# A change to a kernel

A Trainium2 kernel in raw Bass. Each change is traced through the code before it is run; then its result is given, and at the end why.

## The reference

~~~python
import numpy as np
import jax
import jax.numpy as jnp
def _softmax(x, axis=-1):
    return jax.nn.softmax(x, axis=axis)
def _gelu(x):
    return jax.nn.gelu(x, approximate=True)
def _silu(x):
    return jax.nn.silu(x)
def _sigmoid(x):
    return jax.nn.sigmoid(x)
def _layernorm(x, axis=-1, eps=1e-05):
    m = jnp.mean(x, axis=axis, keepdims=True)
    v = jnp.var(x, axis=axis, keepdims=True)
    return (x - m) / jnp.sqrt(v + eps)
def _scatter_add(tgt, idx, src, axis=0):
    return tgt.at[idx].add(src)
def _segment_sum(src, seg, n):
    return jax.ops.segment_sum(src, seg, n)
kernel_name = 'mk_rec_standalone_d1_rec_r8_4c93f6'
def setup_inputs(seed: int=0):
    np.random.seed(seed)
    _w = jnp.asarray
    def _rec_inputs():
        import jax
        import jax.numpy as jnp
        _rk = jax.random.key(seed)
        r_x = jax.random.bernoulli(jax.random.fold_in(_rk, 1), 0.0009984, (1024, 10202)).astype(jnp.float32)
        return r_x
    r_x = _rec_inputs()
    def _L0_rec_setup():
        import jax, jax.numpy as jnp
        import numpy as np
        VOCAB = 10202
        DIM = 32
        BATCH = 512
        key = jax.random.key(seed)
        k1, k2 = jax.random.split(key)
        x = (jax.random.uniform(k1, (BATCH, VOCAB), dtype=jnp.float32) < 0.001).astype(jnp.float32)
        w = jax.random.normal(k2, (VOCAB, DIM), dtype=jnp.float32) * 0.05
        b = jnp.zeros((DIM,), dtype=jnp.float32)
        return {'x': x, 'w': w, 'b': b}
    _L0_rec_all = _L0_rec_setup()
    _L0_rec_in = {k: v for k, v in _L0_rec_all.items() if k in ('w', 'b')}
    del _L0_rec_all
    return {'r_x': r_x, 'L0_rec_w': _L0_rec_in['w'], 'L0_rec_b': _L0_rec_in['b']}
def reference(r_x, L0_rec_w, L0_rec_b):
    import jax
    import jax.numpy as jnp
    def _L0_rec_ref(x, w, b):
        import jax, jax.numpy as jnp
        import numpy as np
        VOCAB = 10202
        DIM = 32
        BATCH = 512
        h = jax.nn.sigmoid(x @ w + b)
        y_pred = jax.nn.sigmoid(h @ w.T)
        return y_pred
    y = _L0_rec_ref(r_x, L0_rec_w, L0_rec_b)
    return y
_drawn_inputs = setup_inputs
def setup_inputs(seed=0):
    import zlib
    import numpy as np
    out = dict(_drawn_inputs(seed))
    spreads = {'L0_rec_b': (0.0, 2.0)}
    factors = {'r_x': 8.0}
    for name, (base, spread) in spreads.items():
        noise = np.random.default_rng([zlib.crc32(name.encode()), seed]).standard_normal(out[name].shape)
        drawn = base * np.exp(spread * noise) if base else spread * noise
        out[name] = jnp.asarray(drawn.astype(out[name].dtype))
    for name, factor in factors.items():
        out[name] = (out[name] * factor).astype(out[name].dtype)
    return out
~~~

## The kernel

This version passes the check below.

~~~python
import concourse.bass as bass
from concourse import mybir
from contextlib import ExitStack
def rec_autoencoder(nc: bass.Bass, x: bass.AP, w: bass.AP, b: bass.AP, y: bass.AP):
    f32 = mybir.dt.float32
    f32r = mybir.dt.float32r
    ALU = mybir.AluOpType
    ACT = mybir.ActivationFunctionType
    ROWS, V = x.shape
    D = w.shape[1]
    P = 128
    GROUPS = P // D
    TILES = ROWS // P
    BLOCKS = -(-V // P)
    LAST = V - (BLOCKS - 1) * P
    ROUND = 4
    ROUNDS = BLOCKS // ROUND
    CHUNK_ROUNDS = 4
    CHUNK = CHUNK_ROUNDS * ROUND * P
    CHUNKS = ROUNDS // CHUNK_ROUNDS
    BANK = 512
    PAIR = 2 * BANK
    PAIRS = -(-V // PAIR)
    BEHIND = 3
    LAG = 2
    SPLIT_AT = 4
    H_COPIES = 2
    TURNED = 4
    FILLS = BLOCKS // ROUND
    FILL_FROM = 6
    assert V > (PAIRS - 1) * PAIR and BLOCKS % (ROUND * CHUNK_ROUNDS) == 0 and ROUNDS == 2 * PAIRS
    x_tiles = x.rearrange("(t p) v -> t p v", p=P)
    y_tiles = y.rearrange("(t p) v -> t p v", p=P)
    def chunk_cols(c):
        return slice(c * CHUNK, min(V, (c + 1) * CHUNK))
    def pair_cols(k):
        return slice(k * PAIR, min(V, (k + 1) * PAIR))
    ctx = ExitStack()
    with ctx:
        def sb(name, shape, dt=f32):
            return ctx.enter_context(nc.sbuf_tensor(name, shape, dt))
        def pb(name, shape):
            return ctx.enter_context(nc.psum_tensor(name, shape, f32))
        def sem(name):
            return ctx.enter_context(nc.semaphore(name))
        x_sb = sb("x_sb", [P, 2 * CHUNKS, CHUNK])
        y_sb = sb("y_sb", [P, CHUNKS, CHUNK])
        w_sb = sb("w_sb", [P, BLOCKS, D])
        w_stack = sb("w_stack", [P, BLOCKS * P], f32r)
        turned = sb("turned", [P, TURNED, ROUND * P])
        quarters = sb("quarters", [P, P])
        h_sb = sb("h_sb", [P, 2, P])
        h_stack = sb("h_stack", [P, 2, P], f32r)
        bias = sb("bias", [P, 1])
        warm = sb("warm", [1, 1])
        ident = sb("ident", [P, P])
        same_d = sb("same_d", [P, P])
        parts = y_sb[:, :, :].rearrange("p a b -> p (a b)").rearrange("p (c g d) -> p c g d", g=GROUPS, d=D)
        turn_ps = [pb(f"turn_ps{i}", [P, BANK]) for i in range(2)]
        sum_ps = [pb(f"sum_ps{i}", [P, BANK]) for i in range(2)]
        logit_ps = [pb(f"logit_ps{i}", [P, PAIR]) for i in range(2)]
        w_loaded = sem("w_loaded")
        w_padded = sem("w_padded")
        bias_loaded = sem("bias_loaded")
        consts_ready = sem("consts_ready")
        pool_step = sem("pool_step")
        part_rounded = sem("part_rounded")
        part_left = sem("part_left")
        parts_copied = sem("parts_copied")
        w_turned = sem("w_turned")
        w_stacked_dve = sem("w_stacked_dve")
        w_stacked_act = sem("w_stacked_act")
        x_loaded = [sem(f"x_loaded{i}") for i in range(2 * CHUNKS)]
        round_turned = sem("round_turned")
        round_copied = sem("round_copied")
        round_summed = sem("round_summed")
        quarters_copied = sem("quarters_copied")
        sum_ready = sem("sum_ready")
        h_ready = sem("h_ready")
        h_split = sem("h_split")
        logits_ready = sem("logits_ready")
        probs_ready = sem("probs_ready")
        stored = [sem(f"stored{i}") for i in range(CHUNKS)]
        def fill_bank(f):
            return logit_ps[f // 2 % 2][:, f % 2 * BANK:(f % 2 + 1) * BANK]
        def fill_stack(f):
            return w_stack[:, f * BANK:(f + 1) * BANK]
        def fills_after(t, r):
            at = ROUNDS * t + r - FILL_FROM - 1
            return [at, at + 1] if at % 2 == 0 and 0 <= at < FILLS else []
        block = ctx.enter_context(nc.Block())
        @block.sync
        def _(sp):
            def load(t, parity, c):
                cols = chunk_cols(c)
                slot = parity * CHUNKS + c
                sp.dma_start(x_sb[:, slot, 0:cols.stop - cols.start],
                             x_tiles[t, :, cols]).then_inc(x_loaded[slot], 16)
            def store(t, k):
                if k % 2:
                    cols = chunk_cols(k // 2)
                    sp.wait_ge(probs_ready, PAIRS * t + k + 1)
                    sp.dma_start(y_tiles[t, :, cols],
                                 y_sb[:, k // 2, 0:cols.stop - cols.start]).then_inc(stored[k // 2], 16)
            def tile_step(t, parity, loads, stores, late_stores):
                for r in range(ROUNDS):
                    if loads and r % CHUNK_ROUNDS == CHUNK_ROUNDS - 1:
                        sp.wait_ge(round_turned, ROUNDS * t + r + 1)
                        load(t + 2, parity, r // CHUNK_ROUNDS)
                    if r % 2:
                        k = r // 2
                        if k < BEHIND and late_stores:
                            store(t - 2, PAIRS - BEHIND + k)
                        if k >= BEHIND and stores:
                            store(t - 1, k - BEHIND)
            for t in range(2):
                for c in range(CHUNKS):
                    load(t, t, c)
            tile_step(0, 0, True, False, False)
            tile_step(1, 1, True, True, False)
            with sp.Fori(0, (TILES - 4) // 2) as i:
                for e in range(2):
                    tile_step(2 * i + 2 + e, e, True, True, True)
            for t in range(TILES - 2, TILES):
                tile_step(t, t % 2, False, True, True)
            for k in range(BEHIND):
                store(TILES - 2, PAIRS - BEHIND + k)
            for k in range(PAIRS):
                store(TILES - 1, k)
            for c in range(CHUNKS):
                sp.wait_ge(stored[c], 16 * TILES)
        @block.gpsimd
        def _(pool):
            steps = [0]
            def step(ins):
                steps[0] += 1
                ins.then_inc(pool_step, 1)
                pool.wait_ge(pool_step, steps[0])
            nc.gpsimd.memset(w_sb[:, BLOCKS - 1, :], 0.0).then_inc(w_padded, 1)
            step(nc.gpsimd.memset(ident[:, :], 0.0))
            step(nc.gpsimd.affine_select(out=ident[:, :], in_=ident[:, :], compare_op=ALU.not_equal, fill=1.0,
                                         base=0, pattern=[[-1, P]], channel_multiplier=1))
            step(nc.gpsimd.memset(same_d[:, :], 0.0))
            for g in range(GROUPS):
                v = same_d[:, :].rearrange("p (g d) -> p g d", d=D)
                ins = nc.gpsimd.affine_select(out=v, in_=v, compare_op=ALU.not_equal, fill=1.0,
                                              base=-g * D, pattern=[[0, GROUPS], [-1, D]], channel_multiplier=1)
                if g < GROUPS - 1:
                    step(ins)
            ins.then_inc(consts_ready, 1)
        @block.scalar
        def _(act):
            def decode(t, k, first):
                cols = pair_cols(k)
                n = cols.stop - cols.start
                act.wait_ge(logits_ready, PAIRS * t + k + 1)
                if not first and k % 2 == 0:
                    act.wait_ge(stored[k // 2], 16 * t)
                at = k % 2 * PAIR
                nc.scalar.activation(y_sb[:, k // 2, at:at + n], logit_ps[k % 2][:, 0:n],
                                     ACT.Sigmoid).then_inc(probs_ready, 1)
            def encode(t, parity):
                act.wait_ge(sum_ready, t + 1)
                for out in (h_sb, h_stack):
                    nc.scalar.activation(out[:, parity, :], sum_ps[parity][:, 0:P], ACT.Sigmoid,
                                         bias=bias[:, 0:1]).then_inc(h_ready, 1)
            def fill(f):
                act.wait_ge(w_turned, f + 1)
                nc.scalar.copy(fill_stack(f), fill_bank(f)).then_inc(w_stacked_act, 1)
            def tile_step(t, parity):
                for k in range(PAIRS):
                    if k == 1:
                        encode(t - 1, parity)
                    if k < BEHIND:
                        decode(t - 2, PAIRS - BEHIND + k, False)
                    else:
                        decode(t - 1, k - BEHIND, False)
            act.dma_start(w_sb[:, 0:BLOCKS - 1, :],
                          w[0:(BLOCKS - 1) * P, :].rearrange("(c p) d -> p c d", p=P)).then_inc(w_loaded, 16)
            act.wait_ge(w_padded, 1)
            act.dma_start(w_sb[0:LAST, BLOCKS - 1, :], w[(BLOCKS - 1) * P:V, :]).then_inc(w_loaded, 16)
            for g in range(GROUPS):
                act.dma_start(bias[g * D:(g + 1) * D, 0:1], b.rearrange("(d o) -> d o", o=1)).then_inc(bias_loaded, 16)
            act.wait_ge(consts_ready, 1)
            nc.scalar.activation(warm[0:1, 0:1], ident[0:1, 0:1], ACT.Sigmoid)
            act.wait_ge(part_rounded, 1)
            nc.scalar.copy(parts[:, :, 2, :], parts[:, :, 0, :]).then_inc(parts_copied, 1)
            act.wait_ge(part_left, 1)
            nc.scalar.copy(parts[:, :, 3, :], parts[:, :, 1, :]).then_inc(parts_copied, 1)
            for r in range(ROUNDS):
                for f in fills_after(0, r)[1:]:
                    fill(f)
            for k in range(PAIRS):
                if k == 1:
                    act.wait_ge(bias_loaded, 16 * GROUPS)
                    encode(0, 0)
                for f in fills_after(1, 2 * k + 1)[1:]:
                    fill(f)
                if k >= BEHIND:
                    decode(0, k - BEHIND, True)
            for k in range(PAIRS):
                if k == 1:
                    encode(1, 1)
                if k < BEHIND:
                    decode(0, PAIRS - BEHIND + k, True)
                else:
                    decode(1, k - BEHIND, False)
            with act.Fori(0, (TILES - 4) // 2) as i:
                for e in range(2):
                    tile_step(2 * i + 3 + e, e)
            tile_step(TILES - 1, TILES % 2)
            decode(TILES - 2, PAIRS - BEHIND, False)
            encode(TILES - 1, (TILES - 1) % 2)
            for k in range(PAIRS - BEHIND + 1, PAIRS):
                decode(TILES - 2, k, False)
            for k in range(PAIRS):
                decode(TILES - 1, k, False)
        @block.vector
        def _(dve):
            def copy_round(t, r, first):
                slot = r % TURNED
                dve.wait_ge(round_turned, ROUNDS * t + r + 1)
                if not (first and r < TURNED):
                    dve.wait_ge(round_summed, ROUNDS * t + r + 1 - TURNED)
                if r < ROUNDS - 1:
                    nc.vector.tensor_copy(turned[:, slot, :], turn_ps[r % 2][:, :]).then_inc(round_copied, 1)
                else:
                    full = (ROUND - 1) * P
                    nc.vector.tensor_copy(turned[:, slot, 0:full], turn_ps[r % 2][:, 0:full])
                    nc.vector.tensor_copy(turned[0:LAST, slot, full:],
                                          turn_ps[r % 2][0:LAST, full:]).then_inc(round_copied, 1)
            def copy_quarters(t, parity, first):
                dve.wait_ge(round_summed, ROUNDS * (t + 1))
                if not first:
                    dve.wait_ge(sum_ready, t)
                nc.vector.tensor_copy(quarters[:, :], sum_ps[parity][:, 0:P]).then_inc(quarters_copied, 1)
            def split_h(t, parity):
                dve.wait_ge(h_ready, H_COPIES * (t + 1))
                low = h_stack[2 * D:4 * D, parity, :]
                nc.vector.tensor_tensor(low, h_sb[2 * D:4 * D, parity, :], low.bitcast(f32),
                                        ALU.subtract).then_inc(h_split, 1)
            def tile_step(t, parity, first):
                for r in range(ROUNDS):
                    copy_round(t, r, False)
                    if r == LAG - 1:
                        copy_quarters(t - 1, 1 - parity, first)
                    if r == SPLIT_AT:
                        split_h(t - 1, 1 - parity)
            def fill(f):
                dve.wait_ge(w_turned, f + 1)
                nc.vector.tensor_copy(fill_stack(f), fill_bank(f)).then_inc(w_stacked_dve, 1)
            for r in range(ROUNDS):
                copy_round(0, r, True)
                if r == LAG - 1:
                    dve.wait_ge(w_loaded, 32)
                    nc.vector.tensor_copy(parts[:, :, 0, :].bitcast(f32r), w_sb[:, :, :]).then_inc(part_rounded, 1)
                    dve.wait_ge(part_rounded, 1)
                    nc.vector.tensor_tensor(parts[:, :, 1, :], w_sb[:, :, :], parts[:, :, 0, :],
                                            ALU.subtract).then_inc(part_left, 1)
                for f in fills_after(0, r)[0:1]:
                    fill(f)
            for r in range(ROUNDS):
                copy_round(1, r, False)
                if r == LAG - 1:
                    copy_quarters(0, 0, True)
                if r == SPLIT_AT:
                    split_h(0, 0)
                for f in fills_after(1, r)[0:1]:
                    fill(f)
            with dve.Fori(0, (TILES - 2) // 2) as i:
                for e in range(2):
                    tile_step(2 * i + 2 + e, e, False)
            copy_quarters(TILES - 1, (TILES - 1) % 2, False)
            split_h(TILES - 1, (TILES - 1) % 2)
        @block.tensor
        def _(pe):
            def turn(t, parity, r):
                bank = turn_ps[r % 2]
                slot = parity * CHUNKS + r // CHUNK_ROUNDS
                for j in range(ROUND):
                    at = (r % CHUNK_ROUNDS * ROUND + j) * P
                    n = P if (r, j) != (ROUNDS - 1, ROUND - 1) else LAST
                    ins = nc.tensor.transpose(bank[0:n, j * P:(j + 1) * P], x_sb[:, slot, at:at + n], ident[:, :])
                ins.then_inc(round_turned, 1)
            def add_round(parity, r):
                for j in range(ROUND):
                    n = P if (r, j) != (ROUNDS - 1, ROUND - 1) else LAST
                    ins = nc.tensor.matmul(sum_ps[parity][j * D:(j + 1) * D, 0:P], w_sb[0:n, ROUND * r + j, :],
                                           turned[0:n, r % TURNED, j * P:(j + 1) * P],
                                           start=(r == 0), stop=(r == ROUNDS - 1))
                ins.then_inc(round_summed, 1)
            def add_quarters(t, parity):
                pe.wait_ge(quarters_copied, t + 1)
                nc.tensor.matmul(sum_ps[parity][:, 0:P], same_d[:, :], quarters[:, :],
                                 start=True, stop=True).then_inc(sum_ready, 1)
            def decode(t, parity, k, free):
                if k == 0:
                    pe.wait_ge(h_split, t + 1)
                if free:
                    pe.wait_ge(probs_ready, PAIRS * t + k - 1)
                cols = pair_cols(k)
                for at in range(cols.start, cols.stop, BANK):
                    n = min(BANK, cols.stop - at)
                    out = logit_ps[k % 2][:, at - cols.start:at - cols.start + n]
                    ins = nc.tensor.matmul(out, h_stack[:, parity, :], w_stack[:, at:at + n], start=True, stop=True)
                ins.then_inc(logits_ready, 1)
            def fill(f):
                if f == 0:
                    pe.wait_ge(part_left, 1)
                    pe.wait_ge(parts_copied, 2)
                if f >= 4:
                    pe.wait_ge(w_stacked_act if f % 2 else w_stacked_dve, f // 2 - 1)
                for j in range(ROUND):
                    lhs = parts[:, f * ROUND + j, :, :].rearrange("p g d -> p (g d)")
                    ins = nc.tensor.transpose(fill_bank(f)[:, j * P:(j + 1) * P], lhs, ident[:, :])
                ins.then_inc(w_turned, 1)
            def round_step(t, parity, use, r, started, reuse):
                if r % CHUNK_ROUNDS == 0:
                    pe.wait_ge(x_loaded[parity * CHUNKS + r // CHUNK_ROUNDS], 16 * use)
                if started or r >= LAG:
                    pe.wait_ge(round_copied, ROUNDS * t + r + 1 - LAG)
                turn(t, parity, r)
                if r >= LAG:
                    if r == LAG and reuse:
                        pe.wait_ge(h_ready, H_COPIES * (t - 1))
                    add_round(parity, r - LAG)
                elif started:
                    add_round(1 - parity, ROUNDS - LAG + r)
                if r == LAG + 1 and started:
                    add_quarters(t - 1, 1 - parity)
            pe.wait_ge(consts_ready, 1)
            for r in range(ROUNDS):
                if r == LAG:
                    pe.wait_ge(w_loaded, 32)
                round_step(0, 0, 1, r, False, False)
                for f in fills_after(0, r):
                    fill(f)
            for r in range(ROUNDS):
                round_step(1, 1, 1, r, True, False)
                for f in fills_after(1, r):
                    fill(f)
                if r % 2 and r // 2 >= BEHIND:
                    if r // 2 == BEHIND:
                        pe.wait_ge(w_stacked_dve, FILLS // 2)
                        pe.wait_ge(w_stacked_act, FILLS // 2)
                    decode(0, 0, r // 2 - BEHIND, r // 2 - BEHIND >= 2)
            with pe.Fori(0, (TILES - 2) // 2) as i:
                for e in range(2):
                    t = 2 * i + 2 + e
                    for r in range(ROUNDS):
                        round_step(t, e, i + 2, r, True, True)
                        if r % 2 and r // 2 < BEHIND:
                            decode(t - 2, e, PAIRS - BEHIND + r // 2, True)
                        if r % 2 and r // 2 >= BEHIND:
                            decode(t - 1, 1 - e, r // 2 - BEHIND, True)
            last = (TILES - 1) % 2
            pe.wait_ge(round_copied, ROUNDS * TILES)
            for r in range(ROUNDS - LAG, ROUNDS):
                add_round(last, r)
            decode(TILES - 2, 1 - last, PAIRS - BEHIND, True)
            add_quarters(TILES - 1, last)
            for k in range(PAIRS - BEHIND + 1, PAIRS):
                decode(TILES - 2, 1 - last, k, True)
            for k in range(PAIRS):
                decode(TILES - 1, last, k, True)
_INS = ['r_x', 'L0_rec_w', 'L0_rec_b']
def kernel(**inputs):
    import numpy as _np
    import concourse.bacc as _bacc
    from concourse import mybir as _mybir
    from concourse.bass_utils import run_bass_kernel_spmd as _run
    nc = _bacc.Bacc("TRN2", target_bir_lowering=False, num_devices=1)
    arrays, args = {}, []
    for name in _INS:
        a = _np.ascontiguousarray(inputs[name])
        arrays[f"in_{name}_dram"] = a
        args.append(nc.dram_tensor(f"in_{name}_dram", a.shape, _mybir.dt.from_np(a.dtype), kind="ExternalInput").ap())
    shape = inputs['r_x'].shape
    args.append(nc.dram_tensor("out_0_dram", shape, _mybir.dt.float32, kind="ExternalOutput").ap())
    rec_autoencoder(nc, *args)
    r = _run(nc, [arrays], core_ids=[0])
    return r.results[0]["out_0_dram"]
~~~

## The check

Each version is built for the chip and then run in the instruction-level simulator with its race detector on. The run must end, and the outputs must be finite and agree with the reference within bounds. A version can fail by a data race, a semaphore race, a deadlock, NaN or inf, wrong values, a read of memory that it has not written, or a refusal by the build. The simulator fills memory that was never written with NaN and refuses most reads of bytes that still belong to an earlier tile.

## Change 1, to the kernel above

~~~diff
--- before.py
+++ after.py
@@ -12,7 +12,8 @@
     GROUPS = P // D
     TILES = ROWS // P
     BLOCKS = -(-V // P)
-    LAST = V - (BLOCKS - 1) * P
+    TAIL = (BLOCKS - 2) * P
+    LAST = (V - TAIL) // 2
     ROUND = 4
     ROUNDS = BLOCKS // ROUND
     CHUNK_ROUNDS = 4
@@ -28,7 +29,7 @@
     TURNED = 4
     FILLS = BLOCKS // ROUND
     FILL_FROM = 6
-    assert V > (PAIRS - 1) * PAIR and BLOCKS % (ROUND * CHUNK_ROUNDS) == 0 and ROUNDS == 2 * PAIRS
+    assert V % 2 == 0 and BLOCKS % 2 == 0 and V > (PAIRS - 1) * PAIR and BLOCKS % (ROUND * CHUNK_ROUNDS) == 0 and ROUNDS == 2 * PAIRS
     x_tiles = x.rearrange("(t p) v -> t p v", p=P)
     y_tiles = y.rearrange("(t p) v -> t p v", p=P)
     def chunk_cols(c):
@@ -84,10 +85,16 @@
         def fill_bank(f):
             return logit_ps[f // 2 % 2][:, f % 2 * BANK:(f % 2 + 1) * BANK]
         def fill_stack(f):
-            return w_stack[:, f * BANK:(f + 1) * BANK]
+            return w_stack[:, f * BANK:(f + 1) * BANK].rearrange("k (a p e) -> k a e p", e=2, p=P)
+        def fill_source(f):
+            return fill_bank(f).rearrange("k (a e p) -> k a e p", e=2, p=P)
+        def words(r, j):
+            return P if r < ROUNDS - 1 or j < ROUND - 2 else LAST
         def fills_after(t, r):
             at = ROUNDS * t + r - FILL_FROM - 1
             return [at, at + 1] if at % 2 == 0 and 0 <= at < FILLS else []
+        tail_loads = [(0, LAST // 16 * 16), (LAST // 16 * 16, LAST)]
+        W_LOADS = 1 + len(tail_loads)
         block = ctx.enter_context(nc.Block())
         @block.sync
         def _(sp):
@@ -136,7 +143,7 @@
                 steps[0] += 1
                 ins.then_inc(pool_step, 1)
                 pool.wait_ge(pool_step, steps[0])
-            nc.gpsimd.memset(w_sb[:, BLOCKS - 1, :], 0.0).then_inc(w_padded, 1)
+            nc.gpsimd.memset(w_sb[:, BLOCKS - 2:BLOCKS, :], 0.0).then_inc(w_padded, 1)
             step(nc.gpsimd.memset(ident[:, :], 0.0))
             step(nc.gpsimd.affine_select(out=ident[:, :], in_=ident[:, :], compare_op=ALU.not_equal, fill=1.0,
                                          base=0, pattern=[[-1, P]], channel_multiplier=1))
@@ -166,7 +173,7 @@
                                          bias=bias[:, 0:1]).then_inc(h_ready, 1)
             def fill(f):
                 act.wait_ge(w_turned, f + 1)
-                nc.scalar.copy(fill_stack(f), fill_bank(f)).then_inc(w_stacked_act, 1)
+                nc.scalar.copy(fill_stack(f), fill_source(f)).then_inc(w_stacked_act, 1)
             def tile_step(t, parity):
                 for k in range(PAIRS):
                     if k == 1:
@@ -175,10 +182,13 @@
                         decode(t - 2, PAIRS - BEHIND + k, False)
                     else:
                         decode(t - 1, k - BEHIND, False)
-            act.dma_start(w_sb[:, 0:BLOCKS - 1, :],
-                          w[0:(BLOCKS - 1) * P, :].rearrange("(c p) d -> p c d", p=P)).then_inc(w_loaded, 16)
+            act.dma_start(w_sb[:, 0:BLOCKS - 2, :].rearrange("p (c e) d -> p c (e d)", e=2),
+                          w[0:TAIL, :].rearrange("(c p e) d -> p c (e d)", p=P, e=2)).then_inc(w_loaded, 16)
             act.wait_ge(w_padded, 1)
-            act.dma_start(w_sb[0:LAST, BLOCKS - 1, :], w[(BLOCKS - 1) * P:V, :]).then_inc(w_loaded, 16)
+            for p0, p1 in tail_loads:
+                act.dma_start(w_sb[p0:p1, BLOCKS - 2:BLOCKS, :].rearrange("p e d -> p (e d)"),
+                              w[TAIL + 2 * p0:TAIL + 2 * p1, :].rearrange("(p e) d -> p (e d)", e=2)
+                              ).then_inc(w_loaded, 16)
             for g in range(GROUPS):
                 act.dma_start(bias[g * D:(g + 1) * D, 0:1], b.rearrange("(d o) -> d o", o=1)).then_inc(bias_loaded, 16)
             act.wait_ge(consts_ready, 1)
@@ -225,7 +235,7 @@
                 if r < ROUNDS - 1:
                     nc.vector.tensor_copy(turned[:, slot, :], turn_ps[r % 2][:, :]).then_inc(round_copied, 1)
                 else:
-                    full = (ROUND - 1) * P
+                    full = (ROUND - 2) * P
                     nc.vector.tensor_copy(turned[:, slot, 0:full], turn_ps[r % 2][:, 0:full])
                     nc.vector.tensor_copy(turned[0:LAST, slot, full:],
                                           turn_ps[r % 2][0:LAST, full:]).then_inc(round_copied, 1)
@@ -248,11 +258,11 @@
                         split_h(t - 1, 1 - parity)
             def fill(f):
                 dve.wait_ge(w_turned, f + 1)
-                nc.vector.tensor_copy(fill_stack(f), fill_bank(f)).then_inc(w_stacked_dve, 1)
+                nc.vector.tensor_copy(fill_stack(f), fill_source(f)).then_inc(w_stacked_dve, 1)
             for r in range(ROUNDS):
                 copy_round(0, r, True)
                 if r == LAG - 1:
-                    dve.wait_ge(w_loaded, 32)
+                    dve.wait_ge(w_loaded, 16 * W_LOADS)
                     nc.vector.tensor_copy(parts[:, :, 0, :].bitcast(f32r), w_sb[:, :, :]).then_inc(part_rounded, 1)
                     dve.wait_ge(part_rounded, 1)
                     nc.vector.tensor_tensor(parts[:, :, 1, :], w_sb[:, :, :], parts[:, :, 0, :],
@@ -278,13 +288,14 @@
                 bank = turn_ps[r % 2]
                 slot = parity * CHUNKS + r // CHUNK_ROUNDS
                 for j in range(ROUND):
-                    at = (r % CHUNK_ROUNDS * ROUND + j) * P
-                    n = P if (r, j) != (ROUNDS - 1, ROUND - 1) else LAST
-                    ins = nc.tensor.transpose(bank[0:n, j * P:(j + 1) * P], x_sb[:, slot, at:at + n], ident[:, :])
+                    at = (r % CHUNK_ROUNDS * ROUND + j // 2 * 2) * P + j % 2
+                    n = words(r, j)
+                    ins = nc.tensor.transpose(bank[0:n, j * P:(j + 1) * P],
+                                              x_sb[:, slot, at:at + 2 * n - 1:2], ident[:, :])
                 ins.then_inc(round_turned, 1)
             def add_round(parity, r):
                 for j in range(ROUND):
-                    n = P if (r, j) != (ROUNDS - 1, ROUND - 1) else LAST
+                    n = words(r, j)
                     ins = nc.tensor.matmul(sum_ps[parity][j * D:(j + 1) * D, 0:P], w_sb[0:n, ROUND * r + j, :],
                                            turned[0:n, r % TURNED, j * P:(j + 1) * P],
                                            start=(r == 0), stop=(r == ROUNDS - 1))
@@ -331,7 +342,7 @@
             pe.wait_ge(consts_ready, 1)
             for r in range(ROUNDS):
                 if r == LAG:
-                    pe.wait_ge(w_loaded, 32)
+                    pe.wait_ge(w_loaded, 16 * W_LOADS)
                 round_step(0, 0, 1, r, False, False)
                 for f in fills_after(0, r):
                     fill(f)
~~~

### Trace

1. The diff, hunk by hunk.
 - Constants: `TAIL = (BLOCKS - 2) * P`, and `LAST = (V - TAIL) // 2`; the assert gains two evenness terms.
 - `fill_stack` becomes a permuted view of `w_stack`; `fill_source` is a new view of a `logit_ps` bank; `words(r, j)`, `tail_loads` and `W_LOADS` are new.
 - Pool: the memset covers blocks `BLOCKS - 2:BLOCKS` of `w_sb`.
 - Scalar: `fill` uses the new views; the `w` load is re-laid in pairs; the tail comes in `len(tail_loads)` DMAs on `w_loaded`.
 - Vector: `full` becomes `(ROUND - 2) * P`; `fill` uses the new views; the `w_loaded` wait is `16 * W_LOADS`.
 - Tensor: `turn` reads `x_sb` at step 2; `add_round` takes `n` from `words`; the `w_loaded` wait changes.

2. Numbers. V = 10202, BLOCKS = 80, ROUNDS = 20, CHUNK = 2048, CHUNKS = 5, PAIRS = 10, TILES = 8, FILLS = 20. TAIL = 78·128 = 9984, V − TAIL = 218, LAST = 109. The assert holds: 10202 and 80 are even, 10202 > 9216, 80 % 16 = 0, and 20 = 2·10. `tail_loads` = [(0, 96), (96, 109)] and W_LOADS = 3. Every name is defined before the block functions use it.

3. The layout of `w_sb`. `w[0:TAIL, :].rearrange("(c p e) d -> p c (e d)", p=P, e=2)` splits 9984 rows into c = 39, p = 128, e = 2. Row c·256 + 2p + e lands in partition p, block 2c + e. Merging `(e d)` is legal in the source, since e steps 32 and d steps 1, and in the destination, where adjacent blocks also step 32. Both shapes are [128, 39, 64], fp32 on both sides, with a contiguous last dim of 64. The destination takes its partitions from dim 0, as the Trainium skill demands of an SBUF-side DMA pattern.

4. The tail DMAs. First: partitions 0–95, source rows 9984–10175, 192 rows as [96, 64]. Second: partitions 96–108, source rows 10176–10201, 26 rows as [13, 64]. The last source row is 10201 = V − 1, so nothing runs out of bounds. Is the destination collapse valid? `w_sb[p0:p1, 78:80, :]` is 64 contiguous elements per partition, so it is.

5. Does the wider memset race a DMA? It writes blocks 78 and 79 on all partitions and increments `w_padded`. The bulk DMA is issued earlier but writes blocks 0–77 only. The tail DMAs follow `act.wait_ge(w_padded, 1)`. Rows 109–127 of blocks 78 and 79 keep zero; every other row is loaded. Closed by that wait.

6. The semaphore. Three DMAs give 16 each, 48 in all, and both readers wait for 48. Can another mix of increments reach 48 early? The total is exactly 48, so the value needs all sixteen from each DMA. The Trainium skill's DMA page warns of two DMAs on one semaphore when the wait is for an intermediate value; here the wait is for the full sum. The PE's wait is at r = 2 of tile 0, before the first `add_round`, and later tiles follow it in PE order. The vector wait precedes the first `parts` copy. The memset's zeros are ordered too, because the tail increments follow `w_padded`.

7. `turn`, first trips. r = 0: j = 0 gives at = 0, slice 0:255:2, 128 elements 0, 2, …, 254. j = 1 gives at = 1, slice 1:256:2, odd elements to 255. j = 2 and 3 start at 256 and 257. Middle trip r = 7, j = 3: at = (12 + 2)·128 + 1 = 1793, stop 2048, last element 2047, inside the 2048-wide slot. Without the `- 1` the stop would be 2049; with it the bound holds.

8. `turn`, last trip. r = 19, slot 4 of the parity, chunk columns 8192–10201, so 2010 are loaded. j = 0, 1: n = 128, elements 1536–1791. j = 2: at = 1792, n = 109, last 1792 + 216 = 2008. j = 3: last 2009. Does it touch the unwritten columns 2010–2047? No, 2009 is the last loaded one. The stepped operand is fp32 in SBUF with dim 0 as partitions and one free dim of step 2; the odd start is still a multiple of 4 bytes, which is the skill's alignment rule. The output is [109, 128] fp32 in one bank. The skill's two-slot pairing hazard of transposes concerns 1- and 2-byte elements, so an odd 109 does not trigger it.

9. Slot reuse. `load(t + 2, ...)` waits for `round_turned` through round 4c + 3. The interleave stays within pairs of blocks, and a pair stays within a round, so no later round reads that chunk. Closed by `sp.wait_ge(round_turned, ROUNDS * t + r + 1)`.

10. `copy_round` at r = 19. `full` = 256. The first copy takes columns 0–255 on 128 partitions, written by j = 0, 1 with n = 128. The second takes `turned[0:109, slot, 256:]` from columns 256–511, written by j = 2, 3 on rows 0–108. Only the second increments `round_copied`. Does that cover the first? The skill states that VectorE's queue is strict FIFO and that an instruction starts after the pipe of its predecessor empties, and the two touch disjoint columns. The readers use `turned[0:n]` with n = 109 for j = 2, 3, so stale rows 109–127 stay unread.

11. `add_round` contraction. At (r, j), e = j % 2, `w_sb` block 4r + j holds word (4r + j − e)·128 + 2p + e. `turned` partition p holds x column (4r + j//2·2)·128 + e + 2p. These are equal. For r = 19, j = 3 both are 9984 + 2p + 1, p < 109, ending at 10201. All 10202 words appear once. The outputs remain 32-partition quadrants at 32j, so `start=(r == 0)` clears a separate quadrant each.

12. `fill`. The PE transposes block 4f + j into columns j·128 of the bank. `fill_source` splits the column as a·256 + e·128 + p, hence block 4f + 2a + e. `fill_stack` writes position f·512 + a·256 + 2p + e. That is the word number, so `w_stack` is in vocabulary order and `decode` may keep its contiguous slices. At f = 0, a = 1, e = 1, p = 3: source column 387 is block 3, partition 3, word 263; the destination is 256 + 6 + 1 = 263. At f = 19, p up to 108 gives words to 10201; the rest are zero and `decode` stops at V.

13. Legality of the new fill operands. Both are [128, 2, 2, 128]: a partition dim and three free dims, within the ISA's 4-D layout cited by the skill. The destination steps are 256, 1, 2 in SBUF with 4-byte elements. The source is one PSUM bank on ScalarE or VectorE, which may read it. Output dtype stays f32r, so the copy still rounds for the matmul. Together a, e, p cover all 512 columns, so nothing of `w_stack` is left unwritten before `decode(0, 0, ...)`, which waits for ten fills from each engine.

14. The `parts` copies read all of `w_sb`, 128 × 80 × 32, every byte from step 3, 4 or 5 before 48. Their alias of `y_sb` and its waits are untouched. No buffer grows.

15. Weighing. The permutation is applied alike to x, to `w` in the encoder, and undone in the fills; bounds, counts and orders close. The riskiest new access is the odd stepped read ending at column 2009 of the last chunk, closed by `x_sb[:, slot, at:at + 2 * n - 1:2]` with n = 109. What remains is a small chance that the builder dislikes a stepped transpose operand or a permuted f32r output. The forecast is a pass.

Verdict before the run: it passes the check (chance of passing: 91 in 100).

### Result

The version passed the check.

## Why change 1 passed

A near version read memory that it had not written, or went out of bounds:

~~~text
RuntimeError: Attempt to read data for sbuf tensor w_sb (id: 8) accessed memory that's partially uninitialized
~~~

From that version to this one (the hunks that bear on the fault; 5 others are left out):

~~~diff
--- before.py
+++ after.py
@@ -13,5 +13,6 @@
     TILES = ROWS // P
     BLOCKS = -(-V // P)
-    LAST = V - (BLOCKS - 1) * P
+    TAIL = (BLOCKS - 2) * P
+    LAST = (V - TAIL) // 2
     ROUND = 4
     ROUNDS = BLOCKS // ROUND
@@ -85,8 +86,14 @@
             return logit_ps[f // 2 % 2][:, f % 2 * BANK:(f % 2 + 1) * BANK]
         def fill_stack(f):
-            return w_stack[:, f * BANK:(f + 1) * BANK]
+            return w_stack[:, f * BANK:(f + 1) * BANK].rearrange("k (a p e) -> k a e p", e=2, p=P)
+        def fill_source(f):
+            return fill_bank(f).rearrange("k (a e p) -> k a e p", e=2, p=P)
+        def words(r, j):
+            return P if r < ROUNDS - 1 or j < ROUND - 2 else LAST
         def fills_after(t, r):
             at = ROUNDS * t + r - FILL_FROM - 1
             return [at, at + 1] if at % 2 == 0 and 0 <= at < FILLS else []
+        tail_loads = [(0, LAST // 16 * 16), (LAST // 16 * 16, LAST)]
+        W_LOADS = 1 + len(tail_loads)
         block = ctx.enter_context(nc.Block())
         @block.sync
@@ -137,5 +144,5 @@
                 ins.then_inc(pool_step, 1)
                 pool.wait_ge(pool_step, steps[0])
-            nc.gpsimd.memset(w_sb[:, BLOCKS - 1, :], 0.0).then_inc(w_padded, 1)
+            nc.gpsimd.memset(w_sb[:, BLOCKS - 2:BLOCKS, :], 0.0).then_inc(w_padded, 1)
             step(nc.gpsimd.memset(ident[:, :], 0.0))
             step(nc.gpsimd.affine_select(out=ident[:, :], in_=ident[:, :], compare_op=ALU.not_equal, fill=1.0,
@@ -177,7 +184,10 @@
                         decode(t - 1, k - BEHIND, False)
             act.dma_start(w_sb[:, 0:BLOCKS - 2, :].rearrange("p (c e) d -> p c (e d)", e=2),
-                          w[0:(BLOCKS - 2) * P, :].rearrange("(c p e) d -> p c (e d)", p=P, e=2)).then_inc(w_loaded, 16)
+                          w[0:TAIL, :].rearrange("(c p e) d -> p c (e d)", p=P, e=2)).then_inc(w_loaded, 16)
             act.wait_ge(w_padded, 1)
-            act.dma_start(w_sb[0:LAST, BLOCKS - 1, :], w[(BLOCKS - 1) * P:V, :]).then_inc(w_loaded, 16)
+            for p0, p1 in tail_loads:
+                act.dma_start(w_sb[p0:p1, BLOCKS - 2:BLOCKS, :].rearrange("p e d -> p (e d)"),
+                              w[TAIL + 2 * p0:TAIL + 2 * p1, :].rearrange("(p e) d -> p (e d)", e=2)
+                              ).then_inc(w_loaded, 16)
             for g in range(GROUPS):
                 act.dma_start(bias[g * D:(g + 1) * D, 0:1], b.rearrange("(d o) -> d o", o=1)).then_inc(bias_loaded, 16)
@@ -249,9 +259,9 @@
             def fill(f):
                 dve.wait_ge(w_turned, f + 1)
-                nc.vector.tensor_copy(fill_stack(f), fill_bank(f)).then_inc(w_stacked_dve, 1)
+                nc.vector.tensor_copy(fill_stack(f), fill_source(f)).then_inc(w_stacked_dve, 1)
             for r in range(ROUNDS):
                 copy_round(0, r, True)
                 if r == LAG - 1:
-                    dve.wait_ge(w_loaded, 32)
+                    dve.wait_ge(w_loaded, 16 * W_LOADS)
                     nc.vector.tensor_copy(parts[:, :, 0, :].bitcast(f32r), w_sb[:, :, :]).then_inc(part_rounded, 1)
                     dve.wait_ge(part_rounded, 1)
~~~

The pass could most easily have broken at the tail of `w_sb`. The bulk DMA now fills only blocks 0 to 77 (`w_sb[:, 0:BLOCKS - 2, :]`), so blocks 78 and 79 need other writers. `nc.gpsimd.memset(w_sb[:, BLOCKS - 2:BLOCKS, :], 0.0)` covers both, and two DMAs from `tail_loads` put rows 9984 to 10201 into partitions 0 to 95 and 96 to 108, after `act.wait_ge(w_padded, 1)`.

The near version has the same bulk load but zeroes and loads block `BLOCKS - 1` alone: 10202 − 10112 = 90 rows. Block 78 has no writer. Its wait for 32 is still met, so `nc.vector.tensor_copy(parts[:, :, 0, :].bitcast(f32r), w_sb[:, :, :])`, which reads all 80 blocks, is the likely reader; the message names `w_sb` and no instruction. That copy stands in the passing version too, where the two-block memset protects it and `16 * W_LOADS` = 48 orders it after all three loads.

The rule that decides is the check's own: such a copy's read of bytes never written is refused, and the message reports it. Whether the near version's values would also have been wrong is not run.

The trace in hindsight. The forecast was right. Steps 3 to 6 and 14 decided it: they give every byte of `w_sb` a writer before the wait for 48. Step 15 ranked the stepped `x_sb` read as riskiest, while the near version broke in `w_sb`.

Step 10 is false in "an instruction starts after the pipe of its predecessor empties": the VectorE page adds that a next op that is not held starts earlier, and that the drain is no visibility fence. Both copies start in quadrant 0 of PSUM and SBUF, so the second is not held. The earlier kernel had this pair, with `full` 384 instead of 256. The simulator accepts it; the chip order stays open.

The pass settles step 15's doubt about what the builder accepts.

To carry over. When a load is shortened so that its last blocks move to a separate tail load, list for each block left out which memset or DMA writes it, and check that the readers' semaphore count includes every one of those loads.
